# A change to a kernel

A Trainium2 kernel in raw Bass. Each change is traced through the code before it is run; then its result is given, and at the end why.

## The inputs

From the reference program:

~~~python
kernel_name = 'mk_perceiver_d2_seqx_r8_c7b535'
~~~

The reference program's inputs, by name, type and shape:

~~~text
x: float32 [64, 32, 256]
ctx_2048: float32 [64, 257, 256]
mask_1xSxS2_ff0: float32 [1, 32, 257]
L0_xattn_Wq: float32 [256, 2048]
L0_xattn_bq: float32 [2048]
L0_xattn_Wk: float32 [256, 512]
L0_xattn_bk: float32 [512]
L0_xattn_Wv: float32 [256, 512]
L0_xattn_bv: float32 [512]
L0_xattn_Wo: float32 [2048, 256]
L0_xattn_qn_w: float32 [128]
L0_xattn_kn_w: float32 [128]
L0_attn_Wq: float32 [256, 256]
L0_attn_k_weight: float32 [512, 256]
L0_attn_v_weight: float32 [512, 256]
L0_attn_Wg: float32 [256, 256]
L0_attn_Wout: float32 [256, 256]
L0_ffn_gate_w: float32 [8, 256]
L0_ffn_w1: float32 [8, 128, 256]
L0_ffn_w2: float32 [8, 256, 128]
L0_ffn_w3: float32 [8, 128, 256]
L0_ffn_ws1: float32 [128, 256]
L0_ffn_ws2: float32 [256, 128]
L0_ffn_ws3: float32 [128, 256]
L1_xattn_ln_w: float32 [256]
L1_xattn_ln_b: float32 [256]
L1_xattn_wq: float32 [2048, 256]
L1_xattn_wq_scale: float32 []
L1_xattn_q_in_scale: float32 [256]
L1_xattn_wqx: float32 [2048, 256]
L1_xattn_wqx_scale: float32 []
L1_xattn_qx_in_scale: float32 [256]
L1_xattn_wk: float32 [1024, 256]
L1_xattn_wk_scale: float32 []
L1_xattn_k_in_scale: float32 [256]
L1_xattn_wv: float32 [1024, 256]
L1_xattn_wv_scale: float32 []
L1_xattn_v_in_scale: float32 [256]
L1_xattn_w_kv_x: float32 [2048, 256]
L1_xattn_qln_w: float32 [128]
L1_xattn_qln_b: float32 [128]
L1_xattn_kln_w: float32 [128]
L1_xattn_kln_b: float32 [128]
L1_xattn_qxln_w: float32 [128]
L1_xattn_qxln_b: float32 [128]
L1_xattn_kxln_w: float32 [128]
L1_xattn_kxln_b: float32 [128]
L1_xattn_wproj: float32 [256, 4096]
L1_xattn_proj_w_scale: float32 []
L1_xattn_proj_in_scale: float32 []
L1_xattn_proj_smooth: float32 [4096]
L1_attn_wq: float32 [256, 256]
L1_attn_wk: float32 [256, 256]
L1_attn_wv: float32 [256, 256]
L1_attn_wo: float32 [256, 256]
L1_attn_lambda_q1: float32 [8]
L1_attn_lambda_k1: float32 [8]
L1_attn_lambda_q2: float32 [8]
L1_attn_lambda_k2: float32 [8]
L1_attn_subln_w: float32 [16]
L1_ffn_SU_ug: float32 [256]
L1_ffn_SU_dp: float32 [1024]
L1_ffn_Wscale_ug: float32 [2048]
L1_ffn_Wscale_dp: float32 [256]
L1_ffn_W_up: float32 [1024, 256]
L1_ffn_W_gate: float32 [1024, 256]
L1_ffn_W_down: float32 [256, 1024]
~~~

## The kernel

This version passes the check below. Parts that the changes do not touch are left out, as marked.

~~~python
import math
from contextlib import ExitStack
import concourse.bass as bass
from concourse import mybir
F32 = mybir.dt.float32
BF16 = mybir.dt.bfloat16
U16 = mybir.dt.uint16
U32 = mybir.dt.uint32
I32 = mybir.dt.int32
ALU = mybir.AluOpType
ACT = mybir.ActivationFunctionType
AX = mybir.AxisListType
# ... lines 13 to 43 left out
        self.sem = ctx.semaphore(name)
# ... lines 45 to 47 left out
    def now(self, i, k):
        assert 1 <= k <= self.per, (self.name, k, self.per)
        return i * (self.per * self.unit) + (self.per + k) * self.unit
# ... lines 51 to 62 left out
def cross_attention(nc, d, X, Yc, ident, layer, tiles):
# ... lines 64 to 74 left out
    with Part(nc) as ctx:
        def sb(name, shape, dt=F32):
            return ctx.enter_context(nc.sbuf_tensor(n + name, shape, dt))
        def bank(name):
            return ctx.enter_context(nc.psum_tensor(n + name, [P, 512], F32))
# ... lines 80 to 142 left out
        TB = [PC[1], PC[1], PC[0], PC[1]]
# ... lines 144 to 248 left out
            def transpose_tokens(t):
                pe.wait_ge(xn_done.sem, xn_done.now(t, 1))
                for c in range(HC):
                    m = pe.transpose(PC[1][:, c * P:(c + 1) * P], xn[:, c * P:(c + 1) * P], ident[:])
                m.then_inc(xt_done.sem, 1)
# ... lines 254 to 540 left out
        def _(dve):
# ... lines 542 to 554 left out
            if L1:
                for w, nh in ((wq, NH), (wk, G)):
                    if w is wk:
# ... lines 558 to 589 left out
            def quantise_tokens(t):
                dve.wait_ge(xt_copied.sem, xt_copied.now(t, 1))
                a, b = qa[:, 0:H], qb[:, 0:H]
                wide = lambda x: x.rearrange("p (c t) -> p c t", c=HC)
                for c in range(HC):
                    w = dve.tensor_scalar(lnT[:, c, :], lnT[:, c, :], vecs[:, c:c + 1], vecs[:, 2 + c:3 + c],
                                          ALU.mult, ALU.add)
                w.then_inc(xq_steps.sem, 1)
                dve.wait_ge(xq_steps.sem, xq_steps.now(t, 1))
                dve.tensor_tensor(wide(a), lnT[:], inv_in[:].unsqueeze(2).to_broadcast([P, HC, P]), ALU.mult
                                  ).then_inc(xq_steps.sem, 1)
                dve.wait_ge(xq_steps.sem, xq_steps.now(t, 2))
                dve.tensor_scalar(b, a, FP8_MAX, -FP8_MAX, ALU.min, ALU.max).then_inc(xq_steps.sem, 1)
# ... lines 603 to 718 left out
            def tile(i, cur, prev, nxt):
                for u in steps(cur):
# ... lines 721 to 743 left out
                    if u == 2 and nxt and L1:
                        quantise_tokens(i + 1)
# ... lines 746 to 757 left out
            if L1:
                token_stats(0, 1)
                norm_tokens(0, 1)
                quantise_tokens(0)
# ... lines 762 to 768 left out
class TokenNorm:
    def __init__(self, ctx, nc, n, X, ident, pt=PT):
        def sb(name, shape):
            return ctx.enter_context(nc.sbuf_tensor(n + name, shape, F32))
# ... lines 773 to 816 left out
    def tensor(self, pe, i, banks):
        pe.wait_ge(self.normed.sem, self.normed.now(i, 1))
        for c in range(HC):
            for t in range(self.pt):
                m = pe.transpose(banks[c][:, t * P:(t + 1) * P], self.xn[:, t, c * P:(c + 1) * P], self.ident[:])
            m.then_inc(self.turned.sem, 1)
    def scalar_copy(self, act, i, banks):
        for c in range(HC):
            act.wait_ge(self.turned.sem, self.turned.now(i, c + 1))
            act.activation(self.xnT[:, c, :], banks[c][:, 0:self.pt * P], ACT.Copy).then_inc(self.copied.sem, 1)
def product_attention(nc, d, X, ident, tiles):
# ... lines 828 to 837 left out
    with Part(nc) as ctx:
        def sb(name, shape, dt=F32):
            return ctx.enter_context(nc.sbuf_tensor(n + name, shape, dt))
        def bank(name):
            return ctx.enter_context(nc.psum_tensor(n + name, [P, 512], F32))
# ... lines 843 to 983 left out
def experts(nc, d, X, ident, tiles):
# ... lines 985 to 989 left out
    with Part(nc) as ctx:
        def sb(name, shape, dt=F32):
            return ctx.enter_context(nc.sbuf_tensor(n + name, shape, dt))
        def bank(name):
            return ctx.enter_context(nc.psum_tensor(n + name, [P, 512], F32))
# ... lines 995 to 1154 left out
def core_attention(nc, d, X, Yc, ident, tiles):
# ... lines 1156 to 1160 left out
    with Part(nc) as ctx:
        def sb(name, shape, dt=F32):
            return ctx.enter_context(nc.sbuf_tensor(n + name, shape, dt))
        def sig(name, per, unit=1):
            return Signal(ctx, nc, n + name, per, unit)
        wqk = sb("wqk", [P, HC, NK * HD])
        wv = sb("wv", [P, HC, G * HD])
        wo = sb("wo", [P, NH, H])
        vecs = sb("vecs", [P, 20])
        smooth = sb("smooth", [P, NH])
        inv_in = sb("inv_in", [P, KINDS * HC])
        inv_sm = sb("inv_sm", [P, NH])
        qw = sb("qw", [P, 2])
        yscale = sb("yscale", [P, 1])
        wmean = sb("wmean", [P, HC * NK])
        eps = sb("eps", [P, 1])
        qa = sb("qa", [P, NH * P])
        qb = sb("qb", [P, NH * P], BF16)
        qe = sb("qe", [P, NH * P], BF16)
        qm = sb("qm", [P, NH * P])
        xa = sb("xa", [P, KINDS * HC * P])
        xb = sb("xb", [P, KINDS * HC * P], BF16)
        xe = sb("xe", [P, KINDS * HC * P], BF16)
        xm = sb("xm", [P, KINDS * HC * P])
        lnT = sb("lnT", [P, HC, P])
        xq = sb("xq", [P, KINDS * HC, P])
        qk = sb("qk", [P, NK, HD])
        qksq = sb("qksq", [P, NK, HD])
        ss = sb("ss", [P, NK])
        rs = sb("rs", [P, NK])
        vn = sb("vn", [P, G, HD])
        qkT = sb("qkT", [P, NK, P])
        ntop = sb("ntop", [P, NH])
        sums = sb("sums", [P, NH])
        rsum = sb("rsum", [P, NH])
        sc = sb("sc", [P, NH, S])
        pr = sb("pr", [P, NH, S])
        prT = sb("prT", [P, NH, S])
        oT = sb("oT", [P, NH, P])
        banks = [ctx.enter_context(nc.psum_tensor(f"{n}B{k}", [P, 512], F32)) for k in range(8)]
        ln = TokenNorm(ctx, nc, n, X, ident, pt=1)
        weights = ctx.semaphore(n + "weights")
        head_weights = [ctx.semaphore(f"{n}head_weights{c}") for c in range(HC)]
        value_weights = ctx.semaphore(n + "value_weights")
        late_weights = ctx.semaphore(n + "late_weights")
        ready = ctx.semaphore(n + "constants_ready")
        setup = ctx.semaphore(n + "setup_steps")
        lstats = sig("ln2_stats", 1)
        lr_done = sig("ln2_rsqrt", 1)
        xn_done = sig("xn_done", 1)
        xt_done = sig("x_transposed", 1)
        xt_copied = sig("xT_copied", 1)
        xq_done = sig("x_quantised", 1)
        p_done = sig("projected", 8)
        p_copied = sig("qk_copied", 6)
        v_copied = sig("v_copied", 2)
        ss_done = sig("squares_summed", 1)
        rs_done = sig("heads_rsqrt", 1)
        qn_done = sig("heads_normed", 1)
        t_done = sig("heads_transposed", 6)
        t_copied = sig("heads_copied", 6)
        s_done = sig("scores_done", 1)
        sub_done = sig("scores_shifted", 1)
        e_done = sig("exp_done", 1)
        pT_done = sig("probs_transposed", 1)
        o_done = sig("heads_out", 1)
        o_copied = sig("heads_quantised", 1)
        y_done = sig("y_done", 1)
        y_copied = sig("y_copied", 1)
        x_log = sig("ln2_log", 1)
        h_log = sig("heads_log", 1)
        x_steps = sig("x_quantise_steps", 8)
        sm_steps = sig("softmax_steps", 4)
        oq_steps = sig("out_quantise_steps", 4)
        oq_sum = sig("out_rounded_up", 1)
        gate = ctx.semaphore(n + "gate")
        block = ctx.open_block()
        @block.sync
        def _(sp):
            sp.dma_start(vecs[:], d["vecs"]).then_inc(weights, 16)
            sp.dma_start(smooth[:], d["smooth"]).then_inc(weights, 16)
            for c in range(HC):
                sp.dma_start(wqk[:, c, :], d["wqk"][c * P:(c + 1) * P, :]).then_inc(head_weights[c], 16)
            sp.dma_start(wv[:], d["wv"].rearrange("(c p) n -> p c n", p=P)).then_inc(value_weights, 16)
            sp.dma_start(wo[:], d["wo"].rearrange("(h p) n -> p h n", p=P)).then_inc(late_weights, 16)
        PB = [0, 1, 2, 0, 1, 2, 3, 0]
        TB = [1, 2, 0, 1, 2, 0]
        XB, YB, SB = banks[5], banks[3], banks[4]
        OB = banks[4:8]
        def run(eng, tile):
            tile(0, None, True, True, True)
            with eng.Fori(0, tiles - 3) as h:
                tile(h + 1, h, True, True, True)
            tile(tiles - 2, tiles - 3, True, True, False)
            tile(tiles - 1, tiles - 2, True, False, False)
            tile(tiles, tiles - 1, False, False, False)
        @block.tensor
        def _(pe):
            for s in (xt_done, p_done, t_done, s_done, o_done, y_done):
                s.prime(pe)
            pe.wait_ge(ready, 1)
            def transpose_tokens(t):
                pe.wait_ge(xn_done.sem, xn_done.now(t, 1))
                for c in range(HC):
                    m = pe.transpose(XB[:, c * P:(c + 1) * P], ln.xn[:, 0, c * P:(c + 1) * P], ident[:])
                m.then_inc(xt_done.sem, 1)
            def project(t, k, h=None):
                kind = (0, 0, 0, 0, 1, 1, 2, 2)[k]
                w = wqk[:, :, k * 512:(k + 1) * 512] if k < 6 else wv[:, :, (k - 6) * 512:(k - 5) * 512]
                if k == 0:
                    pe.wait_ge(xq_done.sem, xq_done.now(t, 1))
                if k == 6 and h is not None:
                    pe.wait_ge(y_copied.sem, y_copied.now(h, 1))
                if k in (3, 4, 5, 7):
                    pe.wait_ge(p_copied.sem, p_copied.now(t, {3: 1, 4: 2, 5: 3, 7: 4}[k]))
                for c in range(HC):
                    m = pe.matmul(banks[PB[k]][:, :], xq[:, kind * HC + c, :], w[:, c, :], start=c == 0,
                                  stop=c == HC - 1)
                m.then_inc(p_done.sem, 1)
# ... lines 1280 to 1285 stand in the diff
                for h in range(4):
                    m = pe.transpose(banks[TB[k]][:, h * P:(h + 1) * P], qk[:, 4 * k + h, :], ident[:])
                m.then_inc(t_done.sem, 1)
            def scores(t):
                pe.wait_ge(t_copied.sem, t_copied.now(t, 6))
                pe.wait_ge(oq_steps.sem, oq_steps.before(t, 1))
                for h in range(NH):
                    for b in range(BT):
                        at = slice(b * S, (b + 1) * S)
                        m = pe.matmul(SB[at, h * S:(h + 1) * S], qkT[:, h, at], qkT[:, NH + h // 2, at],
                                      start=True, stop=True)
                m.then_inc(s_done.sem, 1)
            def weigh_values(t):
                pe.wait_ge(pT_done.sem, pT_done.now(t, 1))
                pe.wait_ge(v_copied.sem, v_copied.now(t, 2))
                for g in range(G):
                    for b in range(BT):
                        at = slice(b * S, (b + 1) * S)
                        m = pe.matmul(OB[b][:, g * 2 * S:(g + 1) * 2 * S], vn[at, g, :],
                                      prT[at, 2 * g:2 * g + 2, :].rearrange("p h q -> p (h q)"),
                                      start=True, stop=True)
                m.then_inc(o_done.sem, 1)
            def project_out(t):
                pe.wait_ge(o_copied.sem, o_copied.now(t, 1))
                for h in range(NH):
                    m = pe.matmul(YB[:, 0:H], oT[:, h, :], wo[:, h, :], start=h == 0, stop=h == NH - 1)
                m.then_inc(y_done.sem, 1)
# ... lines 1313 to 1328 stand in the diff
                    weigh_values(i)
                for k in range(6 if one else 0):
                    transpose_heads(i + 1, k)
            transpose_tokens(0)
            for k in range(8):
                if k == 6:
                    pe.wait_ge(value_weights, 16)
                project(0, k)
            for k in range(6):
                transpose_heads(0, k)
            transpose_tokens(1)
            pe.wait_ge(late_weights, 16)
            run(pe, tile)
        @block.scalar
        def _(act):
            for s in (ln.logged, ln.scaled, x_log, lr_done, xt_copied, ss_done, h_log, rs_done, t_copied, e_done,
                      v_copied):
                s.prime(act)
            act.preload_act_table_set(EXPLN)
            act.wait_ge(ready, 1)
            def rsqrt_tokens(t, k):
                if k == 0:
                    ln.scalar_rsqrt(act, t)
                    return
                act.wait_ge(lstats.sem, lstats.now(t, 1))
                act.activation(ln.lr[:], ln.mv[:, :, 1], ACT.Ln, bias=eps[:]).then_inc(x_log.sem, 1)
                act.wait_ge(x_log.sem, x_log.now(t, 1))
                act.activation(ln.lr[:], ln.lr[:], ACT.Exp, scale=-0.5).then_inc(lr_done.sem, 1)
            def copy_tokens(t):
                act.wait_ge(xt_done.sem, xt_done.now(t, 1))
                act.wait_ge(xq_done.sem, xq_done.before(t, 1))
                act.activation(lnT[:], XB[:, 0:H].rearrange("p (c t) -> p c t", c=HC), ACT.Copy
                               ).then_inc(xt_copied.sem, 1)
            def values(t):
                act.wait_ge(o_done.sem, o_done.before(t, 1))
                for k in range(2):
                    act.wait_ge(p_done.sem, p_done.now(t, 7 + k))
                    act.activation(vn[:, 4 * k:4 * k + 4, :].rearrange("p g e -> p (g e)"), banks[PB[6 + k]][:, :],
                                   ACT.Copy, scale=vecs[:, 16:17]).then_inc(v_copied.sem, 1)
            def square_heads(t, k):
                act.wait_ge(p_copied.sem, p_copied.now(t, k + 1))
                for h in range(4 * k, 4 * k + 4):
                    sq = act.activation(qksq[:, h, :], qk[:, h, :], ACT.Square, accum_out=ss[:, h:h + 1])
                if k == 5:
                    sq.then_inc(ss_done.sem, 1)
            def heads_rsqrt(t):
                act.wait_ge(ss_done.sem, ss_done.now(t, 1))
                act.activation(rs[:], ss[:], ACT.Ln, bias=eps[:], scale=1.0 / HD).then_inc(h_log.sem, 1)
                act.wait_ge(h_log.sem, h_log.now(t, 1))
                act.activation(rs[:], rs[:], ACT.Exp, scale=-0.5).then_inc(rs_done.sem, 1)
            def heads_copy(t):
                act.wait_ge(s_done.sem, s_done.before(t, 1))
                for k in range(6):
                    act.wait_ge(t_done.sem, t_done.now(t, k + 1))
                    w, b = (qw[:, 0:1], qw[:, 1:2]) if k < 4 else (vecs[:, 12:13], vecs[:, 13:14])
                    act.activation(qkT[:, 4 * k:4 * k + 4, :].rearrange("p h t -> p (h t)"), banks[TB[k]][:, :],
                                   ACT.Identity, scale=w, bias=b).then_inc(t_copied.sem, 1)
            def tile(i, h, cur, one, two):
                if cur:
                    act.wait_ge(sub_done.sem, sub_done.now(i, 1))
                    act.activation(pr[:], sc[:], ACT.Exp).then_inc(e_done.sem, 1)
                if one:
                    for k in range(6):
                        square_heads(i + 1, k)
                        if k in (2, 3) and two:
                            rsqrt_tokens(i + 2, k - 2)
                    heads_rsqrt(i + 1)
                if two:
                    copy_tokens(i + 2)
                if one:
                    values(i + 1)
                    heads_copy(i + 1)
            def all_tokens(t):
                rsqrt_tokens(t, 0)
                rsqrt_tokens(t, 1)
                copy_tokens(t)
            all_tokens(0)
            for k in range(6):
                square_heads(0, k)
            heads_rsqrt(0)
            values(0)
            heads_copy(0)
            all_tokens(1)
            run(act, tile)
        @block.gpsimd
        def _(pool):
            for s in (oq_sum, o_copied):
                s.prime(pool)
            def tile(i):
                pool.wait_ge(oq_steps.sem, oq_steps.now(i, 4))
                pool.tensor_tensor(qa[:], qb[:], qm[:], ALU.add).then_inc(oq_sum.sem, 1)
                pool.wait_ge(oq_sum.sem, oq_sum.now(i, 1))
                pool.wait_ge(y_done.sem, y_done.before(i, 1))
                pool.tensor_tensor(oT[:].rearrange("p h t -> p (h t)"), qa[:], qm[:], ALU.subtract
                                   ).then_inc(o_copied.sem, 1)
            with pool.Fori(0, tiles) as i:
                tile(i)
        @block.vector
        def _(dve):
            ln.vector_setup(dve)
            for s in (lstats, xn_done, xq_done, p_copied, qn_done, sub_done, pT_done, y_copied,
                      x_steps, sm_steps, oq_steps):
                s.prime(dve)
            dve.memset(eps[:], 1e-5)
            dve.wait_ge(weights, 16 * 2)
            step = [0]
            def then(ins):
                step[0] += 1
                ins.then_inc(setup, 1)
                dve.wait_ge(setup, step[0])
            for c in range(HC):
                wr = wqk[:, c, :].rearrange("p (h e) -> p h e", e=HD)
                mean = wmean[:, c * NK:(c + 1) * NK]
                dve.wait_ge(head_weights[c], 16)
                then(dve.tensor_reduce(mean, wr, AX.X, ALU.add))
                then(dve.tensor_scalar(mean, mean, 1.0 / HD, None, ALU.mult))
                then(dve.tensor_tensor(wr, wr, mean.unsqueeze(2).to_broadcast([P, NK, HD]), ALU.subtract))
            then(dve.reciprocal(inv_in[:], vecs[:, 4:10]))
            then(dve.reciprocal(inv_sm[:], smooth[:]))
            then(dve.tensor_scalar(qw[:], vecs[:, 10:12], SCALE, None, ALU.mult))
            then(dve.tensor_tensor(yscale[:], vecs[:, 17:18], vecs[:, 18:19], ALU.mult))
            dve.sem_inc(ready, 2)
            def token_stats(t):
                Xt = X[:, t, :]
                dve.bn_stats(ln.stats[:, 0, :], Xt).then_inc(ln.summed.sem, 1)
                dve.wait_ge(ln.summed.sem, ln.summed.now(t, 1))
                dve.sem_inc(gate, 1)
                dve.bn_aggr(ln.mv[:, 0, :], ln.stats[:, 0, :]).then_inc(ln.aggregated.sem, 1)
            def token_stats_again(t):
                Xt = X[:, t, :]
                dve.wait_ge(ln.scaled.sem, ln.scaled.now(t, 1))
                dve.wait_ge(xt_done.sem, xt_done.before(t, 1))
                dve.tensor_scalar(ln.xn[:, 0, :], Xt, ln.mv[:, 0, 0:1], ln.lr[:], ALU.subtract, ALU.mult
                                  ).then_inc(ln.normed.sem, 1)
                dve.wait_ge(ln.normed.sem, ln.normed.now(t, 1))
                dve.bn_stats(ln.stats[:, 0, :], ln.xn[:, 0, :]).then_inc(x_steps.sem, 1)
                dve.wait_ge(x_steps.sem, x_steps.now(t, 1))
                dve.sem_inc(gate, 1)
                dve.bn_aggr(ln.mv[:, 0, :], ln.stats[:, 0, :]).then_inc(lstats.sem, 1)
            def norm_tokens(t):
                dve.wait_ge(lr_done.sem, lr_done.now(t, 1))
                dve.tensor_scalar(ln.xn[:, 0, :], ln.xn[:, 0, :], ln.mv[:, 0, 0:1], ln.lr[:], ALU.subtract, ALU.mult
                                  ).then_inc(xn_done.sem, 1)
            def quantise_tokens(t):
                dve.wait_ge(xt_copied.sem, xt_copied.now(t, 1))
                for c in range(HC):
                    w = dve.tensor_scalar(lnT[:, c, :], lnT[:, c, :], vecs[:, c:c + 1], vecs[:, 2 + c:3 + c],
                                          ALU.mult, ALU.add)
                w.then_inc(x_steps.sem, 1)
                dve.wait_ge(x_steps.sem, x_steps.now(t, 2))
                N = KINDS * HC * P
                a, b, e, m = xa[:, 0:N], xb[:, 0:N], xe[:, 0:N], xm[:, 0:N]
                for k in range(KINDS * HC):
                    w = dve.tensor_scalar(xa[:, k * P:(k + 1) * P], lnT[:, k % HC, :], inv_in[:, k:k + 1], None,
                                          ALU.mult)
                w.then_inc(x_steps.sem, 1)
                dve.wait_ge(x_steps.sem, x_steps.now(t, 3))
                dve.tensor_scalar(b, a, FP8_MAX, -FP8_MAX, ALU.min, ALU.max).then_inc(x_steps.sem, 1)
                dve.wait_ge(x_steps.sem, x_steps.now(t, 4))
                dve.tensor_scalar(e.bitcast(U16), b.bitcast(U16), 0x7F80, None, ALU.bitwise_and
                                  ).then_inc(x_steps.sem, 1)
                dve.wait_ge(x_steps.sem, x_steps.now(t, 5))
                dve.tensor_scalar(m, e, FP8_SMALLEST, FP8_ROUND, ALU.max, ALU.mult).then_inc(x_steps.sem, 1)
                dve.wait_ge(x_steps.sem, x_steps.now(t, 6))
                dve.tensor_tensor(a, b, m, ALU.add).then_inc(x_steps.sem, 1)
                dve.wait_ge(x_steps.sem, x_steps.now(t, 7))
                dve.tensor_tensor(a, a, m, ALU.subtract).then_inc(x_steps.sem, 1)
                dve.wait_ge(x_steps.sem, x_steps.now(t, 8))
                dve.wait_ge(p_done.sem, p_done.before(t, 8))
                dve.tensor_tensor(xq[:], a.rearrange("p (k t) -> p k t", t=P),
                                  vecs[:, 4:10].unsqueeze(2).to_broadcast([P, KINDS * HC, P]), ALU.mult
                                  ).then_inc(xq_done.sem, 1)
            def copy_heads(t, k):
                if k == 0:
                    dve.wait_ge(t_done.sem, t_done.before(t, 6))
                dve.wait_ge(p_done.sem, p_done.now(t, k + 1))
                w = vecs[:, 14:15] if k < 4 else vecs[:, 15:16]
                dve.tensor_scalar(qk[:, 4 * k:4 * k + 4, :].rearrange("p h e -> p (h e)"), banks[PB[k]][:, :], w,
                                  None, ALU.mult).then_inc(p_copied.sem, 1)
            def norm_heads(t):
                dve.wait_ge(rs_done.sem, rs_done.now(t, 1))
                dve.tensor_tensor(qk[:], qk[:], rs[:].unsqueeze(2).to_broadcast([P, NK, HD]), ALU.mult
                                  ).then_inc(qn_done.sem, 1)
            def shift_scores(t):
                sview = SB[:, :].rearrange("p (h k) -> p h k", h=NH)
                dve.wait_ge(s_done.sem, s_done.now(t, 1))
                dve.tensor_reduce(ntop[:], sview, AX.X, ALU.max, negate=True).then_inc(sm_steps.sem, 1)
                dve.wait_ge(sm_steps.sem, sm_steps.now(t, 1))
                dve.tensor_tensor(sc[:], sview, ntop[:].unsqueeze(2).to_broadcast([P, NH, S]), ALU.add
                                  ).then_inc(sub_done.sem, 1)
            def norm_probs(t):
                dve.wait_ge(e_done.sem, e_done.now(t, 1))
                dve.tensor_reduce(sums[:], pr[:], AX.X, ALU.add).then_inc(sm_steps.sem, 1)
                dve.wait_ge(sm_steps.sem, sm_steps.now(t, 2))
                dve.reciprocal(rsum[:], sums[:]).then_inc(sm_steps.sem, 1)
                dve.wait_ge(sm_steps.sem, sm_steps.now(t, 3))
                dve.tensor_tensor(pr[:], pr[:], rsum[:].unsqueeze(2).to_broadcast([P, NH, S]), ALU.mult
                                  ).then_inc(sm_steps.sem, 1)
                dve.wait_ge(sm_steps.sem, sm_steps.now(t, 4))
                dve.wait_ge(o_done.sem, o_done.before(t, 1))
                dve.transpose(prT[:].rearrange("p h k -> p (h k)"), pr[:].rearrange("p h k -> p (h k)")
                              ).then_inc(pT_done.sem, 1)
            def quantise_heads(t):
                wide = qa[:].rearrange("p (h t) -> p h t", h=NH)
                dve.wait_ge(o_done.sem, o_done.now(t, 1))
                dve.wait_ge(o_copied.sem, o_copied.before(t, 1))
                for b in range(BT):
                    w = dve.tensor_tensor(wide[:, :, b * S:(b + 1) * S], OB[b][:, :].rearrange("p (h q) -> p h q", h=NH),
                                          inv_sm[:].unsqueeze(2).to_broadcast([P, NH, S]), ALU.mult)
                w.then_inc(oq_steps.sem, 1)
                dve.wait_ge(oq_steps.sem, oq_steps.now(t, 1))
                dve.tensor_scalar(qb[:], qa[:], FP8_MAX, -FP8_MAX, ALU.min, ALU.max).then_inc(oq_steps.sem, 1)
                dve.wait_ge(oq_steps.sem, oq_steps.now(t, 2))
                dve.tensor_scalar(qe[:].bitcast(U16), qb[:].bitcast(U16), 0x7F80, None, ALU.bitwise_and
                                  ).then_inc(oq_steps.sem, 1)
                dve.wait_ge(oq_steps.sem, oq_steps.now(t, 3))
                dve.tensor_scalar(qm[:], qe[:], FP8_SMALLEST, FP8_ROUND, ALU.max, ALU.mult).then_inc(oq_steps.sem, 1)
            def copy_output(t):
                dve.wait_ge(y_done.sem, y_done.now(t, 1))
                dve.tensor_scalar(Yc[:, t, :], YB[:, 0:H], yscale[:], None, ALU.mult).then_inc(y_copied.sem, 1)
            def tile(i, h, cur, one, two):
                if cur:
                    shift_scores(i)
                if one:
                    copy_heads(i + 1, 0)
                if cur:
                    norm_probs(i)
                if one:
                    copy_heads(i + 1, 1)
                    copy_heads(i + 1, 2)
                if two:
                    token_stats(i + 2)
                if one:
# ... lines 1562 to 1569 stand in the diff
                    norm_tokens(i + 2)
                if one:
                    copy_heads(i + 1, 5)
# ... lines 1573 to 1578 stand in the diff
                token_stats(t)
                token_stats_again(t)
                norm_tokens(t)
                quantise_tokens(t)
            all_tokens(0)
            for k in range(6):
                copy_heads(0, k)
            norm_heads(0)
            all_tokens(1)
            run(dve, tile)
def difference_attention(nc, d, X, ident, tiles):
    n = "a1_"
    NHA = 16
    HALVES = 2 * NHA
    DH = 8
    DV = 2 * DH
    NJ = HALVES // 4
    LAMBDA_INIT = 0.8 - 0.6 * math.exp(-0.3 * 12)
    with Part(nc) as ctx:
        def sb(name, shape, dt=F32):
            return ctx.enter_context(nc.sbuf_tensor(n + name, shape, dt))
        def sig(name, per, unit=1):
            return Signal(ctx, nc, n + name, per, unit)
        wqk = sb("wqk", [P, HC, 2 * NJ * P])
        wv = sb("wv", [P, HC, H])
        wo = sb("wo", [P, HC, H])
        lam = sb("lam", [P, 4, DH])
        lamp = sb("lamp", [P, 2, DH])
        lams = sb("lams", [P, 2])
        lame = sb("lame", [P, 2])
        nlam = sb("nlam", [P, 1])
        subw = sb("subw", [P, DV])
        qkT = sb("qkT", [P, 2 * NJ, P])
        vn = sb("vn", [P, H])
        ntop = sb("ntop", [P, 4, NJ])
        sc = sb("sc", [P, 4, NJ, S])
        pr = sb("pr", [P, 4, NJ, S])
        sums = sb("sums", [P, 4, NJ])
        rsum = sb("rsum", [P, 4, NJ])
        df = sb("df", [P, 2, NJ, S])
        dfT = sb("dfT", [P, 2, NJ, S])
        at = sb("at", [P, H])
        asq = sb("asq", [P, H])
        ass = sb("ass", [P, NHA])
        ars = sb("ars", [P, NHA])
        aT = sb("aT", [P, HC, P])
        eps = sb("eps", [P, 1])
        banks = [ctx.enter_context(nc.psum_tensor(f"{n}B{k}", [P, 512], F32)) for k in range(8)]
        ln = TokenNorm(ctx, nc, n, X, ident, pt=1)
        weights = ctx.semaphore(n + "weights")
        late_weights = ctx.semaphore(n + "late_weights")
        setup = ctx.semaphore(n + "setup_steps")
        lam_exp = ctx.semaphore(n + "lambda_exp")
        gate = ctx.semaphore(n + "gate")
        p_done = sig("projected", 5)
        p_copied = sig("projected_copied", 5)
        s_done = sig("scores_done", 1)
        sub_done = sig("scores_shifted", 1)
        e_done = sig("exp_done", 1)
        dT_done = sig("difference_transposed", 1)
        o_done = sig("heads_out", 1)
        at_copied = sig("heads_read", 1)
        a_sum = sig("squares_summed", 1)
        a_log = sig("squares_log", 1)
        a_rs = sig("heads_rsqrt", 1)
        a_done = sig("heads_normed", 1)
        aT_done = sig("heads_transposed", 1)
        aT_copied = sig("heads_copied", 1)
        y_done = sig("y_done", 1)
        x_added = sig("x_added", 1)
        dchain = Chain(ctx, nc, n + "dve_chain", 1 + 5 + 2)
        block = ctx.open_block()
        @block.sync
        def _(sp):
            for dst, src in ((wqk, d["wqk"].rearrange("(c p) n -> p c n", p=P)),
                             (wv, d["wv"].rearrange("(c p) n -> p c n", p=P)),
                             (lam, d["lam"]), (subw, d["subw"])):
                sp.dma_start(dst[:], src).then_inc(weights, 16)
            sp.dma_start(wo[:], d["wo"].rearrange("(c p) n -> p c n", p=P)).then_inc(late_weights, 16)
        PB = banks[4:6]
        TB, YB = banks[6], banks[7]
# ... lines 1660 to 1667 left out
        def _(pe):
            for s in (ln.turned, p_done, s_done, o_done, aT_done, y_done):
                s.prime(pe)
            def transpose_tokens(t, h=None):
                if h is not None:
                    pe.wait_ge(aT_copied.sem, aT_copied.now(h, 1))
                pe.wait_ge(ln.normed.sem, ln.normed.now(t, 1))
                for c in range(HC):
                    m = pe.transpose(TB[:, c * P:(c + 1) * P], ln.xn[:, 0, c * P:(c + 1) * P], ident[:])
                    m.then_inc(ln.turned.sem, 1)
            def project(t, k):
                if k == 0:
                    pe.wait_ge(ln.copied.sem, ln.copied.now(t, HC))
                pe.wait_ge(p_copied.sem, p_copied.after(t, k - 1))
                for j in range(4 * k, 4 * k + 4):
                    for c in range(HC):
                        m = pe.matmul(PB[k % 2][:, j % 4 * P:(j % 4 + 1) * P], wqk[:, c, j * P:(j + 1) * P],
                                      ln.xnT[:, c, :], start=c == 0, stop=c == HC - 1)
                m.then_inc(p_done.sem, 1)
# ... lines 1687 to 1691 left out
            def scores(t):
# ... lines 1693 to 1695 left out
                for j in range(NJ):
                    for r in range(4):
                        for b in range(BT):
                            rows, tok = slice(32 * r, 32 * r + DH), slice(b * S, (b + 1) * S)
                            m = pe.matmul(banks[r][tok, j * S:(j + 1) * S], qkT[rows, j, tok], qkT[rows, NJ + j, tok],
                                          start=True, stop=True)
                m.then_inc(s_done.sem, 1)
            def weigh_values(t):
                pe.wait_ge(p_copied.sem, p_copied.now(t, 5))
                pe.wait_ge(dT_done.sem, dT_done.now(t, 1))
                pe.sem_inc(gate, 1)
                for h in range(NHA):
                    for b in range(BT):
                        tok = slice(b * S, (b + 1) * S)
                        m = pe.matmul(banks[b][tok, h * DV:(h + 1) * DV], dfT[tok, h % 2, h // 2, :],
                                      vn[tok, h * DV:(h + 1) * DV], start=True, stop=True)
                m.then_inc(o_done.sem, 1)
# ... lines 1713 to 1717 left out
            def project_out(t):
                pe.wait_ge(aT_copied.sem, aT_copied.now(t, 1))
                pe.wait_ge(x_added.sem, x_added.before(t, 1))
                for c in range(HC):
                    m = pe.matmul(YB[:, 0:H], aT[:, c, :], wo[:, c, :], start=c == 0, stop=c == HC - 1)
                m.then_inc(y_done.sem, 1)
            def tile(i, h, cur, one, two):
                if cur:
                    scores(i)
                for k in range(2 if one else 0):
                    project(i + 1, k)
                if h is not None:
                    if one:
                        pe.wait_ge(ln.copied.sem, ln.copied.now(i + 1, HC))
                    transpose_heads(h)
                for k in range(2, 4 if one else 2):
                    project(i + 1, k)
                if h is not None:
                    project_out(h)
                if cur:
                    weigh_values(i)
                if one:
                    project_values(i + 1)
                if two:
# ... lines 1742 to 1744 left out
            for k in range(4):
                project(0, k)
# ... lines 1747 to 1751 left out
        def _(act):
# ... lines 1753 to 1786 left out
            def tile(i, h, cur, one, two):
                if one:
# ... lines 1789 to 1791 left out
                if one:
                    copy_projected(i + 1, 1)
                if h is not None:
                    copy_heads(h)
                if two:
                    ln.scalar_rsqrt(act, i + 2)
                if one:
# ... lines 1799 to 1802 left out
                if one:
                    copy_values(i + 1)
                if two:
# ... lines 1806 to 1815 left out
        def _(dve):
# ... lines 1817 to 1845 left out
            def shift_scores(i):
                dchain.k = 0
                dve.wait_ge(s_done.sem, s_done.now(i, 1))
                for r in range(4):
                    view = banks[r][:, 0:NJ * S].rearrange("p (j k) -> p j k", j=NJ)
                    a = dve.tensor_reduce(ntop[:, r, :], view, AX.X, ALU.max, negate=True)
                link(i, a)
                for r in range(4):
                    view = banks[r][:, 0:NJ * S].rearrange("p (j k) -> p j k", j=NJ)
# ... lines 1855 to 1871 left out
            def norm_heads(i):
# ... lines 1873 to 1875 left out
                for b in range(BT):
                    tok = slice(b * S, (b + 1) * S)
                    a = dve.tensor_copy(at[tok, :], banks[b][tok, 0:H])
# ... lines 1879 to 1888 left out
            def add_output(t):
                dve.wait_ge(y_done.sem, y_done.now(t, 1))
                dve.tensor_tensor(X[:, t, :], X[:, t, :], YB[:, 0:H], ALU.add).then_inc(x_added.sem, 1)
            def tile(i, h, cur, one, two):
                if cur:
                    shift_scores(i)
                if two:
# ... lines 1896 to 1898 left out
                if two:
                    norm_tokens(i + 2)
                if h is not None:
# ... lines 1902 to 1908 left out
def hadamard_ffn(nc, d, X, ident, tiles):
# ... lines 1910 to 1915 left out
    with Part(nc) as ctx:
        def sb(name, shape, dt=F32):
            return ctx.enter_context(nc.sbuf_tensor(n + name, shape, dt))
        def bank(name):
            return ctx.enter_context(nc.psum_tensor(n + name, [P, 512], F32))
# ... lines 1921 to 2097 left out
def lay_out(inputs):
# ... lines 2099 to 2103 left out
    one = lambda a: np.ascontiguousarray(np.broadcast_to(a.reshape(1, 1), (128, 1)))
# ... lines 2105 to 2114 left out
    a["x1_vecs"] = np.concatenate(
        [col(g["L1_xattn_ln_w"]), col(g["L1_xattn_ln_b"]), col(g["L1_xattn_qx_in_scale"]),
         col(g["L1_xattn_qxln_w"]), col(g["L1_xattn_qxln_b"]), col(g["L1_xattn_kxln_w"]), col(g["L1_xattn_kxln_b"]),
         one(g["L1_xattn_wqx_scale"]), one(g["L1_xattn_proj_in_scale"]), one(g["L1_xattn_proj_w_scale"]),
# ... lines 2119 to 2134 left out
    a["c1_vecs"] = np.concatenate(
        [col(g["L1_xattn_" + k]) for k in ("ln_w", "ln_b", "q_in_scale", "k_in_scale", "v_in_scale",
                                           "qln_w", "qln_b", "kln_w", "kln_b")]
        + [one(g["L1_xattn_" + k]) for k in ("wq_scale", "wk_scale", "wv_scale", "proj_in_scale", "proj_w_scale")]
# ... lines 2139 to 2168 left out
~~~

## The check

Each version is built for the chip and then run in the instruction-level simulator with its race detector on. The run must end, and the outputs must be finite and agree with the reference within bounds. A version can fail by a data race, a semaphore race, a deadlock, NaN or inf, wrong values, a read of memory that it has not written, or a refusal by the build. The simulator fills memory that was never written with NaN and refuses most reads of bytes that still belong to an earlier tile.

## Change 1, to the kernel above

~~~diff
--- before.py
+++ after.py
@@ -1280,6 +1280,7 @@
             def transpose_heads(t, k):
                 if k == 0:
                     pe.wait_ge(qn_done.sem, qn_done.now(t, 1))
+                if k == 2:
                     pe.wait_ge(v_copied.sem, v_copied.now(t, 2))
                 if k >= 3:
                     pe.wait_ge(t_copied.sem, t_copied.now(t, k - 2))
@@ -1313,16 +1314,14 @@
             def tile(i, h, cur, one, two):
                 if cur:
                     scores(i)
-                for k in range(4 if one else 0):
+                for k in range(6 if one else 0):
                     project(i + 1, k)
+                if two:
+                    transpose_tokens(i + 2)
                 if h is not None:
                     project_out(h)
-                for k in range(4, 7 if one else 4):
+                for k in range(6, 8 if one else 6):
                     project(i + 1, k, h)
-                if two:
-                    transpose_tokens(i + 2)
-                if one:
-                    project(i + 1, 7)
                 if two:
                     pe.wait_ge(xt_copied.sem, xt_copied.now(i + 2, 1))
                 if cur:
@@ -1562,8 +1561,6 @@
                     copy_heads(i + 1, 3)
                 if two:
                     token_stats_again(i + 2)
-                if h is not None:
-                    copy_output(h)
                 if one:
                     copy_heads(i + 1, 4)
                 if two:
@@ -1573,6 +1570,8 @@
                     norm_heads(i + 1)
                 if two:
                     quantise_tokens(i + 2)
+                if h is not None:
+                    copy_output(h)
                 if cur:
                     quantise_heads(i)
             def all_tokens(t):
~~~

### Trace

1. Hunks in order, all in `core_attention`.
 - `transpose_heads`: the wait on `v_copied` (2 per tile) moves from k == 0 to k == 2. Banks `TB` = 1,2,0,1,2,0.
 - PE `tile`: projections 0..5 run first, then `transpose_tokens(i + 2)` (bank 5), `project_out(h)` (bank 3), then projections 6 and 7 (banks 3 and 0).
 - DVE `tile`: `copy_output(h)` leaves its place before `copy_heads(i + 1, 4)`.
 - DVE `tile`: `copy_output(h)` returns after `quantise_tokens(i + 2)`, before `quantise_heads(i)`. It reads bank 3, writes `Yc` and increments `y_copied`.

2. Does `transpose_heads` at k = 0, 1 overwrite unread values? It writes banks 1 and 2, last filled by projections 4 and 5. The wait on `qn_done` stands behind `norm_heads`, which needs `rs_done`, hence `ss_done`, hence square 5, hence `p_copied` 6. Both banks have been read. Bank 0 holds projection 7 and is first overwritten at k = 2, exactly where `v_copied.now(t, 2)` is now awaited. For k >= 3 the `t_copied` wait covers reuse. Closed.

3. Does `project_out(h)` overwrite bank 3 before the values in it are copied? In trip i, bank 3 last held projection 6 of tile i, issued a trip earlier. `transpose_heads(i, 2)` waited for `v_copied.now(i, 2)` before that trip ended, so ACT has finished with the bank. Closed.

4. Does the earlier `transpose_tokens(i + 2)` hit bank 5 while `quantise_heads(h)` reads it as `OB[1]`? It waits for `xn_done.now(i + 2, 1)`. DVE issues that increment after `quantise_heads(h)`, which itself waits on `oq_steps` 1 after its bank reads. `scores(i)` also waits on `oq_steps.before`, the name for the previous tile's count. Closed.

5. Projections 3, 4, 5 need `p_copied` 1, 2, 3 of tile i+1. DVE supplies these with `copy_heads` 0, 1, 2, none behind `copy_output` now. `copy_heads` 4 and 5 need only `p_done` 5 and 6, which PE supplies before any wait on output. So PE and DVE advance through `norm_tokens(i + 2)`, and PE transposes the tokens. ACT finishes the squares, runs `heads_rsqrt`, and `copy_tokens(i + 2)` gives `xt_copied`. DVE enters `quantise_tokens(i + 2)`.

6. What does the end of `quantise_tokens` require? `dve.wait_ge(p_done.sem, p_done.before(t, 8))` with t = i + 2. The body of `before` is left out; `now` is `i * 8 + 8 + k`, and the guarded buffer `xq` is read by projections 6 and 7 (kind 2) of the previous tile, so `before(t, 8)` is taken as the value of `now(t - 1, 8)`. The eighth increment of tile i+1 comes from `project(i + 1, 7)`.

7. What does PE need to reach projection 7? Before it stands `project(i + 1, 6, h)`, with `pe.wait_ge(y_copied.sem, y_copied.now(h, 1))` whenever h is not None. That increment comes only from `copy_output(h)`, now after `quantise_tokens(i + 2)` on DVE.

8. First trip: `tile(0, None, ...)`: h is None, so no wait on `y_copied` and no `copy_output`. Projections 6 and 7 of tile 1 run, `p_done` reaches 8 (prime) + 8 + 8 = 24, and `quantise_tokens(2)`, needing 24, passes.

9. Loop trip h = 0, i = 1. PE issues `scores(1)`, projections 0..5 of tile 2, taking `p_done` to 24 + 6 = 30, then `transpose_tokens(3)` and `project_out(0)`. It then waits for `y_copied` >= `now(0, 1)` = 0 + 1 + 1 = 2, while the semaphore holds 1 from priming. DVE in `quantise_tokens(3)` waits for `p_done` >= 32. Nobody else raises either: ACT's `values(2)` only waits on `p_done` 7, and pool touches neither. The two queues cannot go past their waits.

10. Before the change, `copy_output(h)` stood ahead of `quantise_tokens`, so this edge did not exist. Last trips: `tile(tiles - 2, ...)` has two False, so there is no quantising and no cycle; the loop runs `tiles - 3` trips. The value of `tiles` is not printed; any value of at least 4 enters the cycle.

11. Forecast: banks and values are ordered, but the PE–DVE cycle between `y_copied` and `p_done` is met on every schedule in the first loop trip, so the run should stop in a deadlock.

Verdict before the run: it deadlocks (chance of passing: 3 in 100).

### Result

The version deadlocked.

~~~text
DeadlockException: Deadlock detected!
simulate(): machine quiescent with 15 timeline(s) still parked — deadlock:
  Core 0: PE waits for DVE, DVE waits for PE.
  The program has branches, so an instruction said to be still to come may never run.
  Core 0: PE is stuck at I-6272 (Matmult, kernel.py:1277): c1_y_copied (Sem237) is 1 and must be >= 2. DVE I-7340 (TensorScalarPtr, kernel.py:1547) would add 1, but comes 2 instructions after I-7332, where DVE is stuck; 3 more instructions would add to it.
  Core 0: DVE is stuck at I-7332 (TensorTensor, kernel.py:1497): c1_projected (Sem222) is 30 and must be >= 32. PE I-6225 (Matmult, kernel.py:1277) adds 1 on each pass of its loop, and PE is stuck in that loop at I-6272; 15 more instructions would add to it.
  Core 0: SP is stuck at I-7438 (EventSemaphore, just after kernel.py:1245): barrier_Pool_Activation_PE_DVE_SP_release (Sem97) is 0 and must be >= 1. PL I-7441 (EventSemaphore, just before kernel.py:41) would add 4, but comes 9 instructions after I-6981, where PL is stuck; 8 more instructions would add to it.
  Core 0: ACT is stuck at 
~~~

## Trying a fix

Step 9 found this. PE's `c1_y_copied` is 1 of 2; DVE's `c1_projected` is 30 of 32. `copy_output(h)` must precede the wait in `quantise_tokens(i + 2)`; placing it after `norm_heads(i + 1)` keeps it late and PE's new order. The message is cut at ACT.

~~~diff
--- before.py
+++ after.py
@@ -1569,8 +1569,8 @@
                     copy_heads(i + 1, 5)
                     norm_heads(i + 1)
+                if h is not None:
+                    copy_output(h)
                 if two:
                     quantise_tokens(i + 2)
-                if h is not None:
-                    copy_output(h)
                 if cur:
                     quantise_heads(i)
~~~

`copy_output(h)` needs `y_done`, which follows projections 0 to 5, `transpose_tokens(i + 2)` and `project_out(h)`. DVE has by then issued `copy_heads` 0 to 5, `norm_tokens` and `norm_heads`, so PE gets there. `y_copied` then frees projections 6 and 7, and `p_done` reaches 32. No count or space changes. The remaining risk is a race in the new PE order that the deadlock hid; the bank waits, checked again, cover it. Chance of passing: 92 in 100.

The patched version passed the check.

The pass confirms that calling `copy_output(h)` ahead of `quantise_tokens` cures the cycle; the patched version was not run on a chip. It gives up the token quantising ahead of the output copy; a call just ahead of the `p_done` wait would keep most of that. "must precede the wait" holds only while projection 6 awaits `y_copied`, because `YB` shares its bank.

## Why change 1 failed

An increment that another engine awaits may not stand behind a wait which that engine satisfies only later in its own queue. Before the change `copy_output(h)` stood ahead of `copy_heads(i + 1, 4)`, so no such wait came first. A chip would be expected to hang too (not run): the Trainium skill's page on hangs names an unsatisfiable set of semaphore waits as a usual cause.

The trace in hindsight. Steps 6, 7 and 9 decided it. Step 6 rested on the left-out body of `before`, and the printed 32 bears it out for `p_done`; step 4 leaned on the same name for `oq_steps`.

Step 9 is false in "ACT's `values(2)` only waits on `p_done` 7": it first awaits `o_done.before(t, 1)`, then `p_done` counts 7 and 8. The cycle is unaffected, since ACT increments neither semaphore.

The deadlocked run left the bank arguments of steps 2 to 4 untested for later trips. The patched version keeps PE's new order and the moved `v_copied` wait, and its run to the end showed no race there.

To carry over. When a change moves the instruction that signals a semaphore to a later place on its engine, check every wait it now stands behind, and whether the engine that must satisfy that wait is itself held, directly or through other engines, until the moved signal comes.
